# A change to a kernel

A Trainium2 kernel in Tile. Each change is traced through the code before it is run; then its result is given, and at the end why.

## The inputs

From the reference program:

~~~python
kernel_name = 'mk_xattn_ffn_d1_seqx_r2_9b4629'
~~~

The reference program's inputs, by name, type and shape:

~~~text
x: float32 [8, 1024, 512]
ctx_768: float32 [8, 64, 384]
L0_xattn_Wq: float32 [512, 512]
L0_xattn_Wk: float32 [384, 512]
L0_xattn_Wv: float32 [384, 512]
L0_xattn_Wo: float32 [512, 512]
L0_xattn_bo: float32 [512]
L0_ffn_w_gate: float32 [2048, 512]
L0_ffn_w_up: float32 [2048, 512]
L0_ffn_w_down: float32 [512, 2048]
~~~

## The kernel

This version passes the check below. Parts that the changes do not touch are left out, as marked.

~~~python
from contextlib import ExitStack
import concourse.bass as bass
import concourse.tile as tile
from concourse import mybir
from concourse.bass import ts
from concourse.masks import make_identity
from concourse._compat import with_exitstack
F32 = mybir.dt.float32
BF16 = mybir.dt.bfloat16
U16 = mybir.dt.uint16
FP8 = mybir.dt.float8e4
AF = mybir.ActivationFunctionType
ALU = mybir.AluOpType
AX = mybir.AxisListType
PSUM = bass.MemoryType.PSUM
ET = mybir.EngineType
ALL = {ET.PE, ET.Activation, ET.DVE, ET.Pool, ET.SP}
P = 128
HEADS = 8
EPS = 1e-5
CLIP = 1e-5
MAGIC = 12582912.0
# ... lines 23 to 37 left out
):
    nc = tc.nc
    B, S, D = x.shape
    L, C = context.shape[1:]
    FF = w_gate.shape[0]
    ND = D // P
    NC = C // P
    NF = FF // P
    NS = FF // 512
    BL = B * L
    NT = S // P
    NQ = NT // 2
    NU = B * NT
    LEAD = 6
    HALF = FF // 2
    assert D == 512 and L * 2 == P and D == HEADS * 64 and BL == 512
    const = ctx.enter_context(tc.tile_pool(name="const", bufs=1))
    apool = ctx.enter_context(tc.tile_pool(name="apool", bufs=1))
    small = ctx.enter_context(tc.tile_pool(name="small", bufs=4))
    fpool = ctx.enter_context(tc.tile_pool(name="fpool", bufs=2))
    psum = ctx.enter_context(tc.tile_pool(name="psum", bufs=1, space=PSUM))
    ctx.enter_context(tc.manual_schedule(engines=ALL))
    rounds = {"product": [6, 7], "bank": [0, 1, 2, 3, 4, 5], "x": [6], "z": [7], "y": [7]}
    def next_bank(kind, name):
        n = rounds[kind].pop(0)
        rounds[kind].append(n)
        return psum.tile([P, 512], F32, tag=f"bank_{n}", name=name)
    def product(name):
        return next_bank("product", name)
    def bank(name):
        return next_bank("bank", name)
    def transposed(name):
        return bank(name).rearrange("p (n m) -> p n m", n=ND)
    ident = const.tile([P, P], F32, name="ident")
    make_identity(nc, ident)
    magic = const.tile([P, 1], F32, name="magic")
    nc.vector.memset(magic, MAGIC)
    minus_magic = const.tile([P, 1], F32, name="minus_magic")
    nc.vector.memset(minus_magic, -MAGIC)
    neg_half = const.tile([P, 3], F32, name="neg_half")
    nc.gpsimd.memset(neg_half, -0.5)
    wq_t = const.tile([P, ND, D], F32, name="wq_t")
    wo_sb = const.tile([P, ND, D], F32, name="wo_sb")
    bo_sb = const.tile([P, D], F32, name="bo_sb")
    k_t = const.tile([P, ND, BL], F32, name="k_t")
    v_t = const.tile([P, ND, BL], F32, name="v_t")
    wg_t = const.tile([P, NF, ND // 2, P], U16, name="wg_t")
    arena = const.tile([P, 2 * ND * FF], BF16, name="arena")
# ... lines 86 to 92 left out
    )
    def every_other(pairs, e):
        return pairs.bitcast(FP8).rearrange("p (m e) -> p e m", e=2)[:, e]
    def in_chunks(whole):
        return whole.rearrange("q (c p e) -> q c e p", p=P, e=2)
    def as_chunks(row):
        return row.rearrange("q (c e p) -> q c e p", p=P, e=2)
    score_rooms = [const.tile([P, ND, 512], F32, name=f"score_w_{i}") for i in range(3)]
    value_rooms = [const.tile([P, ND, D], F32, name=f"value_w_{i}") for i in range(3)]
    x_room = const.tile([P, 12 * D], F32, name="x_room")
    ones = x_room[:, 10 * D :][:, :P]
    nc.vector.memset(ones, 1.0)
    ln_room = const.tile([P, 4 * D], F32, name="ln_room")
    room = const.tile([P, 6 * D * 2], F32, name="room")
    h_rooms = [room[:, ts(i, 2 * D)] for i in range(3)]
    hq_rooms = [room[:, 6 * D + i * D :][:, :D].bitcast(BF16) for i in range(2)]
# ... lines 109 to 112 left out
    LATE = NU - 10
# ... lines 114 to 116 left out
    w_step = const.tile([P, 3], F32, name="w_step")
    w_scale = const.tile([P, 3], F32, name="w_scale")
    x_in = x.rearrange("b (p q r) d -> b q p r d", p=P, q=NQ)
    x_out = out.rearrange("b (p q r) d -> b q p r d", p=P, q=NQ)
    x_tiles = {}
    def load_x(pair):
        t = x_room[:, ts(pair % 6, 2 * D)].rearrange("p (r d) -> p r d", r=2)
        nc.sync.dma_start(out=t, in_=x_in[pair // NQ, pair % NQ])
        x_tiles[pair] = t
    def x_tile(i):
        return x_tiles[i // 2][:, i % 2, :]
    at = 0
    def early(*shape):
        nonlocal at
        n = 2 * shape[0] * shape[1]
        t = arena[:, at : at + n].bitcast(F32).rearrange("p (n d) -> p n d", n=shape[0])
        at += n
        return t
# ... lines 135 to 139 left out
    def transpose_context(c):
        held["context", c] = pt = transposed(f"ctx_tp_{c}")
        for k in range(NC):
            n, d = (0, k) if c == NC else (1 + k, c)
            nc.tensor.transpose(pt[:, k, :], ctx_sb[:, n, ts(d, P)], ident)
    def copy_context(c, copy):
        frm = held["context", c][:, :NC, :]
        if c == NC:
            copy(ctx_t[:, :, : 2 * L], frm)
        else:
            copy(ctx_t[:, c, 2 * L :], frm.rearrange("p n m -> p (n m)"))
    early_cols, late_cols = slice(0, 2 * L), slice(2 * L, BL)
    def project_context(w_sb, j, cols, name):
        pm = bank(f"{name}_{j}")[:, : cols.stop - cols.start]
        for c in range(NC):
            nc.tensor.matmul(
                pm, lhsT=w_sb[:, c, ts(j, P)], rhs=ctx_t[:, c, cols],
                start=(c == 0), stop=(c == NC - 1),
            )
        held[name, j] = pm
    def copy_projected(to, j, cols, name, copy):
        copy(to[:, j, cols], held[name, j])
    def transpose_wq(j):
        held["wq", j] = pt = transposed(f"wq_tp_{j}")
        for n in range(ND):
            nc.tensor.transpose(pt[:, n, :], wq_sb[:, n, ts(j, P)], ident)
    def centre_wq(j):
        row = held["wq", j].rearrange("p n m -> p (n m)")
        st = small.tile([P, 6], F32, tag="st", name=f"st_wq_{j}")
        nc.vector.bn_stats(st, row)
        mv = small.tile([P, 2], F32, tag="mv", name=f"mv_wq_{j}", bufs=8)
        nc.vector.bn_aggr(mv, st)
        nc.vector.tensor_scalar(wq_t[:, j, :], row, mv[:, 0:1], 0.125, ALU.subtract, ALU.mult)
    score_w, value_w = {}, {}
    held = {}
    def score_products(two, c):
        for b in (2 * two, 2 * two + 1):
            score_w[b] = score_rooms[b % 3]
        pm = [bank(f"score_ps_{two}_{c}_{h}") for h in range(2)]
# ... lines 179 to 185 left out
        held["score", c] = pm
    def score_copies(two, c, h, copy):
        frm = held["score", c][h].rearrange("p (j b l) -> p b j l", j=ND, b=2)
        for b in range(2):
            to = score_w[2 * two + b][:, c, :].rearrange("p (j h l) -> p h j l", j=ND, h=2)
            copy(to[:, h], frm[:, b])
    def value_products(two, j):
        for b in (2 * two, 2 * two + 1):
            value_w[b] = value_rooms[b % 3]
        pm = [bank(f"value_ps_{two}_{j}_{h}") for h in range(2)]
        for h in range(2):
            rows = slice(64 * h, 64 * h + 64)
            nc.tensor.matmul(
                pm[h], lhsT=v_t[rows, j, ts(two, 2 * L)], rhs=wo_sb[rows, j, :],
                start=True, stop=True,
            )
        held["value", j] = pm
    def value_copies(two, j, h, copy):
        for b in range(2):
            to = value_w[2 * two + b][64 * h : 64 * h + 64, j, :]
            frm = held["value", j][h][64 * b : 64 * b + 64, :]
            if j == 0 and h == 0:
                nc.vector.tensor_tensor(to, frm, bo_sb[64 * b : 64 * b + 64, :], ALU.add)
            else:
                copy(to, frm)
    def mean_var(src, name, to=None):
        st = small.tile([P, 6], F32, tag="st", name=f"st_{name}")
        nc.vector.bn_stats(st, src)
        if to is None:
            to = small.tile([P, 2], F32, tag="mv", name=f"mv_{name}", bufs=8)
        nc.vector.bn_aggr(to, st)
        return to
    def inverse_std(var, name):
        n = var.shape[1]
        ve = small.tile([P, n], F32, tag=f"ve_{n}", name=f"ve_{name}")
        nc.gpsimd.tensor_scalar(ve, var, EPS, 1.0, ALU.add, ALU.mult)
        rs = small.tile([P, n], F32, tag=f"rs_{n}", name=f"rs_{name}", bufs=8)
        nc.gpsimd.tensor_tensor(rs, ve, neg_half[:, :n], ALU.pow)
        return rs
    def norm_stats(*tiles):
        tiles = [t for t in tiles if t]
        n = len(tiles)
        mv = small.tile([P, n, 2], F32, tag=f"mv_{n}", name=f"mv_{tiles[0].name}", bufs=8)
        for i, t in enumerate(tiles):
            t.x = x_tile(t.i)
            t.mv = mean_var(t.x, t.name, mv[:, i, :])
        rs = inverse_std(mv[:, :, 1], tiles[0].name)
        for i, t in enumerate(tiles):
            t.rs = rs[:, i : i + 1]
    def act_scale(am, steps, name, dq=None):
        step = small.tile([P, 1], F32, tag="step", name=f"step_{name}")
        nc.vector.tensor_scalar(step, am, CLIP, 1.0 / 127.0, ALU.max, ALU.mult)
        scale = small.tile([P, 1], F32, tag="scale", name=f"scale_{name}")
        nc.vector.reciprocal(scale, step)
        if dq is None:
            dq = small.tile([P, 2], F32, tag="dq", name=f"dq_{name}")
        n = steps.shape[1]
        nc.vector.tensor_scalar(dq[:, :n], steps, step, None, ALU.mult)
        return scale, dq
    def split(src, name, room):
        halves = apool.tile([P, 2, D], U16, tag=f"{room}2", name=f"split_{name}")
        nc.gpsimd.tensor_copy(halves, src.bitcast(U16).rearrange("p (d h) -> p h d", h=2))
        halves_t = apool.tile([P, 2 * ND, P], U16, tag=f"{room}2_t", name=f"split_t_{name}")
        nc.sync.dma_start_transpose(out=halves_t, in_=halves.rearrange("p h d -> p (h d)"))
        return halves_t
    def join(copy, halves_t, name):
        whole = apool.tile(
            [P, ND, P], F32, tag=f"{name[0]}_t", name=f"{name[0]}_t_{name}", bufs=2
        )
        copy(
            whole.rearrange("p c t -> p (c t)").bitcast(U16).rearrange("p (m h) -> p h m", h=2),
            halves_t.rearrange("p (h c) t -> p h (c t)", h=2),
        )
        return whole
    class Attention:
        def __init__(self, i):
            self.i, self.b, self.name = i, i // NT, f"a{i}"
        def transpose_x(self):
            self.x = x_tile(self.i)
            self.pt = transposed(f"x_tp_{self.name}")
            for c in range(ND):
                nc.tensor.transpose(self.pt[:, c, :], self.x[:, ts(c, P)], ident)
        def copy_x(self):
            self.x_t = apool.tile([P, ND, P], F32, tag="x_t", name=f"x_t_{self.name}", bufs=2)
            nc.scalar.copy(self.x_t, self.pt)
        def split_x(self):
            self.x = x_tile(self.i)
            self.x2_t = split(self.x, f"x_{self.name}", "x")
        def join_x(self):
            self.x_t = join(nc.scalar.copy, self.x2_t, f"x_{self.name}")
        def split_p(self, room="p"):
            self.p2_t = split(self.p.rearrange("p h l -> p (h l)"), f"p_{self.name}", room)
        def join_p(self, copy):
            self.p_t = join(copy, self.p2_t, f"p_{self.name}")
        def scores(self, chunks):
            if chunks[0] == 0:
                self.pm = product(f"scores_{self.name}")
            for c in chunks:
                nc.tensor.matmul(
                    self.pm, lhsT=self.x_t[:, c, :], rhs=score_w[self.b][:, c, :],
                    start=(c == 0), stop=(c == ND - 1),
                )
        def new_p(self):
            self.p = apool.tile([P, HEADS, L], F32, tag="p", name=f"p_{self.name}", bufs=2)
        def less_maximum(self, scores=None):
            if scores is None:
                scores = self.pm.rearrange("p (h l) -> p h l", h=HEADS)
                self.new_p()
            pm = scores
            mx = small.tile([P, HEADS], F32, tag="mx", name=f"mx_{self.name}")
            nc.vector.tensor_reduce(mx, pm, AX.X, ALU.max)
            nc.vector.tensor_tensor(
                self.p, pm, mx.unsqueeze(2).to_broadcast([P, HEADS, L]), ALU.subtract
            )
        def exponentials(self):
            nc.scalar.activation(self.p, self.p, AF.Exp, scale=self.rs)
        def sums(self):
            sm = small.tile([P, HEADS], F32, tag="sm", name=f"sm_{self.name}")
            nc.vector.tensor_reduce(sm, self.p, AX.X, ALU.add)
            self.rc = small.tile([P, HEADS], F32, tag="rc", name=f"rc_{self.name}")
            nc.vector.reciprocal(self.rc, sm)
        def probabilities(self):
            rc = self.rc.unsqueeze(2).to_broadcast([P, HEADS, L])
            nc.gpsimd.tensor_tensor(self.p, self.p, rc, ALU.mult)
        def transpose_p(self):
            self.pt = transposed(f"p_tp_{self.name}")
            p = self.p.rearrange("p h l -> p (h l)")
            for j in range(ND):
                nc.tensor.transpose(self.pt[:, j, :], p[:, ts(j, P)], ident)
        def copy_p(self):
            self.p_t = apool.tile([P, ND, P], F32, tag="p_t", name=f"p_t_{self.name}", bufs=2)
            nc.scalar.copy(self.p_t, self.pt)
        def output(self, chunks):
            if chunks[0] == 0:
                self.pm = product(f"attn_{self.name}")
            for j in chunks:
                nc.tensor.matmul(
                    self.pm, lhsT=self.p_t[:, j, :], rhs=value_w[self.b][:, j, :],
                    start=(j == 0), stop=(j == ND - 1),
                )
        def residual(self):
            nc.vector.tensor_tensor(self.x, self.pm, self.x, ALU.add)
    def block(w, i, j):
        return w[:, ts(i, 2), ts(j, 2 * P)]
    def weight_sums(w, sums, which=(1, 3, 2, 4)):
        w11, w12, w21, w22 = (block(w, i, j) for i in range(2) for j in range(2))
        for n in which:
            to, plus, less = {
                1: (sums[0], w12, w11), 2: (sums[1], w22, sums[0]),
                3: (w12, w22, w12), 4: (sums[2], w21, sums[1]),
            }[n]
            nc.gpsimd.tensor_tensor(to, plus, less, ALU.subtract)
    class Seven:
        def __init__(self, name, lefts, w, sums):
            self.name, self.lefts, self.w, self.sums, self.banks = name, lefts, w, sums, {}
        def left(self, t, i):
            return self.lefts[t][:, ts(i, 2), :]
        def add(self):
            p11, p12, p21, p22 = (self.left(t, i) for t in range(2) for i in range(2))
            s1, s2, s3, s4 = block_sums
            nc.gpsimd.tensor_tensor(s1, p21, p22, ALU.add)
            nc.gpsimd.tensor_tensor(s2, s1, p11, ALU.subtract)
            nc.gpsimd.tensor_tensor(s3, p11, p21, ALU.subtract)
            nc.gpsimd.tensor_tensor(s4, p12, s2, ALU.subtract)
        def product(self, which):
            s1, s2, s3, s4 = block_sums
            p, w, first = {
                "x1": (self.left(0, 0), block(self.w, 0, 0), True),
                "x2": (s2, self.sums[1], False),
                "x3": (s3, block(self.w, 0, 1), False),
                "x4": (self.left(1, 1), self.sums[2], False),
                "z1": (s1, self.sums[0], True),
                "z2": (s4, block(self.w, 1, 1), False),
                "y": (self.left(0, 1), block(self.w, 1, 0), True),
            }[which]
            if first:
                self.banks[which[0]] = next_bank(which[0], f"{which[0]}_{self.name}")
            pm = self.banks[which[0]][:, : 2 * P]
            for c in range(2):
                nc.tensor.matmul(
                    pm, lhsT=p[:, c, :], rhs=w[:, c, :], start=first and c == 0,
                    stop=c == 1, skip_group_check=not first,
                )
            return pm
    class Pair:
        def __init__(self, i):
            self.tiles = att[2 * i], att[2 * i + 1]
            self.b, self.name = self.tiles[0].b, f"pair{i}"
        def start_scores(self):
            lefts = [t.x_t for t in self.tiles]
            self.seven = Seven(f"s_{self.name}", lefts, score_w[self.b], score_sums)
        def start_output(self):
            lefts = [t.p_t for t in self.tiles]
            self.seven = Seven(f"o_{self.name}", lefts, value_w[self.b], value_sums)
# ... lines 380 to 382 left out
        }
        def scores(self, which):
            pm = self.seven.product(which)
            if which == "y":
                for t in self.tiles:
                    t.new_p()
            t, n = self.places[which]
            to = self.tiles[t].p.rearrange("p h l -> p (h l)")[:, ts(n, 2 * P)]
            if which in ("y", "x2", "z1", "x4"):
                return lambda: nc.scalar.copy(to, pm)
            return lambda: nc.vector.tensor_tensor(to, to, pm, ALU.add)
        def output(self, which):
            pm = self.seven.product(which)
            t, n = self.places[which]
            to = self.tiles[t].x[:, ts(n, 2 * P)]
            return lambda: nc.vector.tensor_tensor(to, to, pm, ALU.add)
    class FeedForward:
        def __init__(self, i):
            self.i, self.name = i, f"f{i}"
            self.last = i == NU - 1
        def normalise(self):
            self.ln = ln_room[:, ts(self.i % 2, D)]
            nc.vector.tensor_scalar(
                self.ln, self.x, self.mv[:, 0:1], self.rs, ALU.subtract, ALU.mult
            )
        def scale_x(self):
            am = small.tile([P, 1], F32, tag="am", name=f"am_x_{self.name}")
            nc.vector.tensor_reduce(am, self.ln, AX.X, ALU.max, apply_absolute_value=True)
            late = late_dq[:, ts(self.i % 8, 2)] if self.i >= LATE else None
            self.scale, self.dq = act_scale(am, w_step[:, 0:2], f"x_{self.name}", late)
        def quantise_x(self):
            self.round_x()
            self.shrink_x()
            self.turn_x()
        def round_x(self):
            nc.scalar.activation(self.ln, self.ln, AF.Identity, bias=magic, scale=self.scale)
        def shrink_x(self):
            self.xq = fpool.tile([P, D], BF16, tag="xq", name=f"xq_{self.name}", bufs=1)
            nc.gpsimd.tensor_scalar(
                as_chunks(self.xq), in_chunks(self.ln), -MAGIC, 1.0, ALU.add, ALU.mult
            )
        def turn_x(self):
            if self.i >= LATE:
                self.xq_t = late_xq_t[:, ts(self.i % 8, ND), :]
            else:
                self.xq_t = fpool.tile([P, ND, P], BF16, tag="xq_t", name=f"xq_t_{self.name}")
            nc.sync.dma_start_transpose(out=self.xq_t, in_=self.xq)
        def gate_up(self, s):
            if s == 0:
                self.h, self.ps = [], {}
                n = 4 if self.last else 2
                self.am = small.tile([P, n], F32, tag="am_h", name=f"am_h_{self.name}")
            if s % 2 == 0:
                self.h.append(h_rooms[(2 * self.i + s // 2) % 3])
            pg = bank(f"g_{self.name}_{s}")
            pu = bank(f"u_{self.name}_{s}")
            for ps, w_t in ((pg, wg_t), (pu, wu_t)):
                for c in range(ND):
                    rhs = w_t[:, ts(s, 4), c // 2, :].bitcast(FP8)
                    nc.tensor.matmul(
                        ps, lhsT=self.xq_t[:, c, :],
                        rhs=rhs.rearrange("p n (f e) -> p n e f", e=2)[:, :, c % 2],
                        start=(c == 0), stop=(c == ND - 1),
                    )
            self.ps[s] = pg, pu
        def intermediate(self, s):
            self.gated(s)
            self.largest(s)
        def gated(self, s):
            pg, pu = self.ps[s]
            h = self.h[s // 2]
            sg = ln_room[:, 2 * D + s % 2 * D :][:, :D]
            nc.scalar.activation(sg, pg, AF.Silu, scale=self.dq[:, 0:1])
            nc.vector.scalar_tensor_tensor(
                h[:, ts(s % 2, 512)], pu, self.dq[:, 1:2], sg, ALU.mult, ALU.mult
            )
        def largest(self, s):
            h = self.h[s // 2]
            if self.last:
                part = h[:, ts(s % 2, 512)]
                nc.vector.tensor_reduce(
                    self.am[:, s : s + 1], part, AX.X, ALU.max, apply_absolute_value=True
                )
            elif s % 2 == 1:
                nc.vector.tensor_reduce(
                    self.am[:, s // 2 : s // 2 + 1], h, AX.X, ALU.max, apply_absolute_value=True
                )
        def scale_h(self):
            am = small.tile([P, 1], F32, tag="am", name=f"am_{self.name}")
            nc.vector.tensor_reduce(am, self.am, AX.X, ALU.max)
            self.scale, self.dq = act_scale(am, w_step[:, 2:3], f"h_{self.name}")
        def quantise_h(self, i):
            self.hq_t = hq_t_rooms[self.i % 2]
            h, hq = self.h[i], hq_rooms[i]
            nc.scalar.activation(h, h, AF.Identity, bias=magic, scale=self.scale)
            nc.gpsimd.tensor_scalar(as_chunks(hq), in_chunks(h), -MAGIC, 1.0, ALU.add, ALU.mult)
            nc.sync.dma_start_transpose(out=self.hq_t[:, ts(i, NF // 2), :], in_=hq)
        def output(self):
            pm = product(f"down_{self.name}")
            for f in range(NF):
                nc.tensor.matmul(
                    pm, lhsT=self.hq_t[:, f, :], rhs=every_other(wd_t[:, f // 2, :], f % 2),
                    start=(f == 0), stop=(f == NF - 1),
                )
            nc.vector.scalar_tensor_tensor(
                self.x, pm, self.dq[:, 0:1], self.x, ALU.mult, ALU.add
            )
            pair = self.i // 2
            if self.i == NU - 2:
                nc.sync.dma_start(out=x_out[pair // NQ, pair % NQ][:, 0, :], in_=self.x)
            elif self.i % 2 == 1:
                nc.sync.dma_start(out=x_out[pair // NQ, pair % NQ], in_=x_tiles[pair])
        def quantise_h_last(self):
            self.hq_t = last_hq_t
            h = self.h[0]
            for q in range(2):
                nc.scalar.activation(
                    h[:, ts(q, 512)], h[:, ts(q, 512)], AF.Identity, bias=magic, scale=self.scale
                )
            nc.vector.tensor_scalar(self.h[1], self.h[1], self.scale, MAGIC, ALU.mult, ALU.add)
            nc.vector.tensor_scalar(
                as_chunks(hq_rooms[1]), in_chunks(self.h[1]), -MAGIC, 1.0, ALU.add, ALU.mult
            )
            for q in range(2):
                nc.gpsimd.tensor_scalar(
                    as_chunks(hq_rooms[0][:, ts(q, 512)]), in_chunks(h[:, ts(q, 512)]),
                    -MAGIC, 1.0, ALU.add, ALU.mult,
                )
            for i in (1, 0):
                nc.sync.dma_start_transpose(
                    out=self.hq_t[:, ts(i, NF // 2), :], in_=hq_rooms[i]
                )
        def output_last(self):
            pm = [product(f"down_{self.name}_{n}")[:, : D // 2] for n in range(2)]
            halves = list(range(NF // 2, NF)), list(range(NF // 2))
            for part in halves:
                for n in range(2):
                    for f in part:
                        rhs = every_other(wd_t[:, f // 2, ts(n, D // 2)], f % 2)
                        nc.tensor.matmul(
                            pm[n], lhsT=self.hq_t[:, f, :], rhs=rhs,
                            start=(f == halves[0][0]), stop=(f == halves[1][-1]),
                        )
            pair = self.i // 2
            for n in range(2):
                x = self.x[:, ts(n, D // 2)]
                nc.vector.scalar_tensor_tensor(x, pm[n], self.dq[:, 0:1], x, ALU.mult, ALU.add)
                nc.sync.dma_start(
                    out=x_out[pair // NQ, pair % NQ][:, 1, ts(n, D // 2)], in_=x
                )
    weights = [(w_gate, wg_t), (w_up, wu_t), (w_down, wd_t)]
    chunks = {}
# ... lines 535 to 549 left out
        chunks[i, c] = t
    sums = [small.tile([P, 4], F32, tag=f"wsum_{i}", name=f"wsum_{i}", bufs=1) for i in range(3)]
    unused = arena[:, 6 * NC * D :][:, :2048]
    def chunk_sum(n, on_scalar):
        i, c = divmod(n, 4)
        t, to = chunks[i, c], sums[i][:, c : c + 1]
        if on_scalar:
            nc.scalar.activation(unused, t, AF.Abs, accum_out=to)
        else:
            nc.vector.tensor_reduce(to, t, AX.X, ALU.add, apply_absolute_value=True)
    def weight_total(i):
        held["total", i] = small.tile([P, 1], F32, tag="wtot", name=f"wtot_{i}")
        nc.vector.tensor_reduce(held["total", i], sums[i], AX.X, ALU.add)
    def spread_total(i):
        held["mean", i] = pm = bank(f"wtot_ps_{i}")
        nc.tensor.matmul(pm[:, 0:1], lhsT=ones, rhs=held["total", i], start=True, stop=True)
    def weight_scale(i):
        nc.vector.tensor_scalar(
            w_step[:, i : i + 1], held["mean", i][:, 0:1], 1.0 / (FF * D), CLIP, ALU.mult, ALU.max
        )
        nc.vector.reciprocal(w_scale[:, i : i + 1], w_step[:, i : i + 1])
    rounded_by = {}
    def part(n):
        return chunks[n // 8, n % 8 // 2][:, ts(n % 2, 1024)]
    def round_half(n, where):
        scale = w_scale[:, n // 8 : n // 8 + 1]
        rounded_by[n] = where
        if where == "a":
            nc.scalar.activation(part(n), part(n), AF.Identity, bias=magic, scale=scale)
        else:
            engine = nc.vector if where == "v" else nc.gpsimd
            engine.tensor_scalar(part(n), part(n), scale, MAGIC, ALU.mult, ALU.add)
    def shrink_half(n):
        tag = ("x2", "p2", "x2_t", "p2_t")[n % 4]
        held["half", n] = wq = apool.tile([P, 2 * D], BF16, tag=tag, name=f"wq_{n}")
        if rounded_by[n] == "a":
            nc.gpsimd.tensor_scalar(wq, part(n), -MAGIC, 1.0, ALU.add, ALU.mult)
        else:
            held["half", n] = signs = wq[:, :D].bitcast(FP8)
            nc.scalar.activation(signs, part(n), AF.Sign, bias=minus_magic, saturate=False)
    def clip_half(n):
        wq = held["half", n]
        clipped = apool.tile([P, 2 * D], FP8, tag="clipped", name=f"clipped_{n}", bufs=2)
        held["half", n] = clipped
        nc.vector.tensor_scalar(clipped, wq, -1.0, 1.0, ALU.max, ALU.min, saturate=False)
    def turn_half(n):
        i, c, g = n // 8, n % 8 // 2, n % 2
        w_t = weights[i][1]
        if i < 2:
            to = w_t[:, 4 * c + 2 * g :][:, :2].rearrange("p n c f -> p (n c) f")
        else:
            to = w_t[:, ts(g, 4), ts(c, P)]
        nc.sync.dma_start_transpose(out=to, in_=held["half", n].bitcast(U16))
    att = [Attention(i) for i in range(NU)]
    ffn = [FeedForward(i) for i in range(NU)]
    both = list(range(ND // 2)), list(range(ND // 2, ND))
    every = list(range(ND))
    rows = context.rearrange("b l c -> (b l) c").rearrange("(n p) c -> p n c", p=P)
    first_loads = [
        (ctx_sb[:, :1, :], rows[:, :1, :]),
# ... lines 610 to 616 left out
    copies = {"a": nc.scalar.copy, "v": nc.vector.tensor_copy}
    def ffn_stats(part):
        f = ffn[0]
        if part == "a":
            f.x = x_tile(0)
            f.mv = mean_var(f.x, f.name)
        elif part == "b":
            f.rs = inverse_std(f.mv[:, 1:2], f.name)
        elif part == "c":
            f.normalise()
            f.scale_x()
        else:
            {"d": f.round_x, "e": f.shrink_x, "f": f.turn_x}[part]()
    def keep(table, i, value):
        table[i] = value
    means = {}
    kinds = {
        "load": lambda n: nc.sync.dma_start(out=first_loads[n][0], in_=first_loads[n][1]),
        "load_x": load_x,
        "chunk": load_chunk,
        "context": transpose_context,
        "copy_context": lambda c, e: copy_context(c, copies[e]),
        "wq": transpose_wq,
        "centre_wq": centre_wq,
        "k": lambda j: project_context(wk_sb, j, early_cols, "k"),
        "copy_k": lambda j, e: copy_projected(k_t, j, early_cols, "k", copies[e]),
        "v": lambda j: project_context(wv_sb, j, early_cols, "v"),
        "copy_v": lambda j, e: copy_projected(v_t, j, early_cols, "v", copies[e]),
        "k_late": lambda j: project_context(wk_sb, j, late_cols, "k_late"),
        "copy_k_late": lambda j, e: copy_projected(k_t, j, late_cols, "k_late", copies[e]),
        "v_late": lambda j: project_context(wv_sb, j, late_cols, "v_late"),
        "copy_v_late": lambda j, e: copy_projected(v_t, j, late_cols, "v_late", copies[e]),
        "score": lambda c: score_products(0, c),
        "score_copies": lambda c, e: score_copies(0, c, "va".index(e), copies[e]),
        "value": lambda j: value_products(0, j),
        "value_copies": lambda j, e: value_copies(0, j, "va".index(e), copies[e]),
        "mean_var": lambda i: keep(means, i, mean_var(x_tile(i), f"a{i}")),
# ... lines 654 to 663 left out
        "attend": lambda i: att[i].output(every),
        "residual": lambda i: att[i].residual(),
        "sum": lambda n, e: chunk_sum(n, e == "a"),
        "total": weight_total,
        "spread": spread_total,
        "scale": weight_scale,
        "round": round_half,
        "shrink": shrink_half,
        "clip": clip_half,
        "turn": turn_half,
        "ffn": ffn_stats,
    }
    order = """
        load.0 load.1 load.2 load.6 load_x.0 load.3 chunk.0 chunk.1 chunk.2 chunk.3 context.3
        load.4 load.5 copy_context.3.v load_x.1 chunk.4 k.2 k.0 copy_k.2.v k.1 copy_k.0.a k.3
        copy_k.1.v wq.1 copy_k.3.v wq.2 centre_wq.1 wq.3 context.1 context.2 copy_context.1.a
        context.0 centre_wq.2 copy_context.2.a transpose_x.0 copy_context.0.a copy_x.0
        centre_wq.3 wq.0 chunk.5 chunk.6 chunk.7 mean_var.0 load_x.2 v.1 centre_wq.0 v.0
        inverse_std.0 copy_v.1.a v.3 sum.0.a v_late.1 copy_v.3.v mean_var.1 copy_v.0.v
        inverse_std.1 score.3 sum.1.v score.1 score_copies.3.a k_late.0 score_copies.1.a
        score_copies.3.v sum.2.a score_copies.1.v copy_v_late.1.v copy_k_late.0.v score.0
        sum.3.a score.2 score_copies.0.v k_late.3 score_copies.2.v score_copies.2.a total.0
        score_copies.0.a spread.0 v_late.2 copy_k_late.3.a scale.0 round.0.v round.5.a
        round.6.g value.3 mean_var.3 round.4.g shrink.0 round.2.v v_late.3 inverse_std.3
        value_copies.3.a turn.0 value_copies.3.v round.3.a value.0 mean_var.2 sum.4.a scores.0
        value_copies.0.v inverse_std.2 copy_v_late.2.v sum.5.a round.1.v copy_v_late.3.v
        transpose_x.1 maximum.0 sum.6.a v.2 k_late.1 copy_v.2.a sum.7.v exp.0 v_late.0
        copy_x.1 value_copies.0.a scores.1 sums.0 shrink.1 total.1 copy_v_late.0.v
        probabilities.0 mean_var.5 shrink.2 turn.1 copy_k_late.1.v inverse_std.5 round.7.a
        mean_var.4 turn.2 transpose_p.0 transpose_x.2 shrink.3 maximum.1 value.2 copy_p.0
        chunk.8 copy_x.2 inverse_std.4 chunk.9 spread.1 value.1 clip.3 shrink.4 scale.1 turn.3
        scores.2 value_copies.2.a value_copies.1.v round.13.g turn.4 exp.1 shrink.5
        value_copies.2.v value_copies.1.a round.9.g clip.5 shrink.6 transpose_x.3 sums.1
        round.14.g turn.5 attend.0 copy_x.3 maximum.2 probabilities.1 round.12.a turn.6
        round.8.g sum.9.v exp.2 shrink.7 round.15.a scores.3 round.10.g shrink.8 clip.7
        chunk.10 sums.2 round.11.g turn.7 shrink.9 residual.0 probabilities.2 transpose_p.1
        ffn.a shrink.10 chunk.11 transpose_x.4 k_late.2 maximum.3 copy_p.1 copy_x.4 sum.10.v
        exp.3 attend.1 turn.9 shrink.11 turn.8 copy_k_late.2.a sums.3 turn.11 sum.8.v sum.11.a
        probabilities.3 transpose_p.2 turn.10 scores.4 shrink.12 copy_p.2 total.2 residual.1
        shrink.13 clip.12 turn.12 transpose_x.5 maximum.4 shrink.14 spread.2 turn.13 copy_x.5
        scale.2 shrink.15 attend.2 round.21.a round.17.v turn.14 round.16.g clip.15 exp.4
        load_x.3 round.20.g round.22.v turn.15 shrink.16 sums.4 round.18.g transpose_p.3
        turn.16 shrink.17 residual.2 scores.5 ffn.b copy_p.3 round.19.g turn.17 mean_var.6
        shrink.18 probabilities.4 ffn.c turn.18 shrink.19 attend.3 inverse_std.6 round.23.g
        shrink.20 turn.19 maximum.5 ffn.d turn.20 shrink.21 exp.5 transpose_p.4 residual.3
        ffn.e transpose_x.6 copy_p.4 clip.21 ffn.f copy_x.6 sums.5 attend.4 shrink.22 turn.21
        probabilities.5 shrink.23 turn.22 turn.23 residual.4
    """
    for entry in order.split():
        kind, n, *on = entry.split(".")
        kinds[kind](int(n) if n.isdigit() else n, *on)
    load_x(4)
    weight_sums(score_w[1], score_sums)
    weight_sums(value_w[0], value_sums, (1, 2))
    def quantised(k):
        if k < NU - 11:
            return [k + 1]
        late = {11: [10, 9], 10: [8], 9: [7], 8: [6, 5], 6: [4, 3], 5: [2], 4: [1]}
        return [NU - i for i in late.get(NU - k, [])]
    def downs(k):
        late = NU - 7
        if k < late:
            return [k - 1] if k > 0 else []
        return {late: [], NU - 1: [NU - 3, NU - 2], NU: [NU - 1]}.get(k, [k - 2])
    pairs = [Pair(i) for i in range(NU // 2)]
    FIRST = NT // 2
    for k in range(NU + 1):
        f = ffn[k] if k < NU else None
        quant, extra = ([ffn[i] for i in quantised(k)] + [None, None])[:2]
        alone = att[k + LEAD] if k < 2 else None
        even = k % 2 == 0
        after = att[k + LEAD + 2] if k + LEAD + 2 < NU else None
        scored = pairs[(k + LEAD) // 2] if even and FIRST <= (k + LEAD) // 2 < NU // 2 else None
        soft = pairs[(k + LEAD - 1) // 2] if not even and FIRST <= (k + LEAD - 1) // 2 < NU // 2 else None
        joined = pairs[(k + LEAD - 2) // 2] if even and FIRST <= (k + LEAD - 2) // 2 < NU // 2 else None
        done = pairs[(k + 3) // 2] if not even and 3 <= k < NU - 6 else None
        if k == NU - 6:
            done = pairs[-1]
        if k == 0:
            prev = att[LEAD - 1]
            prev.transpose_p()
            prev.copy_p()
            att[LEAD + 1].transpose_x()
            norm_stats(att[LEAD + 1], quant, after)
        elif (k == 1 or even and k != 2 or k > NU - 6) and k != NU - 6 and quant:
            norm_stats(quant, extra, after)
        b, at = divmod(k + LEAD + 2, NT)
        rounding = [0, 1] if k > 0 and f else []
        def round_next(n):
            for i in rounding[:n]:
                ffn[k - 1].quantise_h(i)
            del rounding[:n]
# ... lines 756 to 758 left out
        if after and even and k != 2:
            after.split_x()
        def part(which):
            if scored:
                return scored.scores(which)
            return done.output(which) if done else lambda: None
# ... lines 765 to 838 left out
        if scored:
            t = scored.tiles[0]
            t.less_maximum(t.p)
        if f:
            f.largest(1)
        if extra:
            extra.normalise()
        if not even and 5 + k // 2 < NU // 2:
            load_x(5 + k // 2)
        if f:
            f.gate_up(2)
            f.intermediate(2)
        part("x4")()
        if after and even:
            after.join_x()
        if scored:
            t = scored.tiles[1]
            t.less_maximum(t.p)
        if extra:
            extra.scale_x()
        if f:
            f.gate_up(3)
            f.gated(3)
        if k in (0, 2):
            att[LEAD + k // 2].join_p(nc.gpsimd.tensor_copy)
        if joined and k < NU - 6:
            joined.tiles[1].join_p(nc.gpsimd.tensor_copy)
        if quant and not early:
            quant.quantise_x()
        if soft:
            soft.tiles[0].join_p(nc.scalar.copy)
            soft.tiles[1].split_p("px"[k == NU - 7])
            if k == NU - 7:
                soft.tiles[1].join_p(nc.gpsimd.tensor_copy)
        if even and 2 <= k < NU - 6 or k == NU - 7:
            following = pairs[(k + 5) // 2]
            following.start_output()
            following.seven.add()
        elif not even and k < NU - 8:
            following = pairs[(k + LEAD + 1) // 2]
            following.start_scores()
            following.seven.add()
        if extra:
            extra.quantise_x()
        if k == NU - 7:
            norm_stats(ffn[k + 3], ffn[k + 4])
        ready = list(scored.tiles) if scored else [att[LEAD + 1]] if k == 1 else []
        if ready:
            nc.scalar.preload_act_table(AF.Exp)
            for t in ready:
                t.exponentials()
            nc.scalar.preload_act_table(AF.Silu)
        if f:
            f.largest(3)
        if k == 1:
            alone.sums()
            alone.probabilities()
            alone.split_p()
        if after and even:
            att[after.i + 1].split_x()
        if at == 0 and 0 < k and b < B:
            weight_sums(score_w[b], score_sums)
        if f:
            f.scale_h()
            if f.last:
                f.quantise_h_last()
        if k + LEAD < NU:
            two, at = divmod(k + LEAD, 2 * NT)
            if two + 1 < B // 2:
                if 8 <= at < 12:
                    score_products(two + 1, at - 8)
                    for h in range(2):
                        score_copies(two + 1, at - 8, h, nc.scalar.copy)
                elif 12 <= at:
                    value_products(two + 1, at - 12)
                    for h in range(2):
                        value_copies(two + 1, at - 12, h, nc.scalar.copy)
        for i in downs(k):
            if i == NU - 1:
                ffn[i].output_last()
            else:
                ffn[i].output()
_INS = [
    "x", "ctx_768", "L0_xattn_Wq", "L0_xattn_Wk", "L0_xattn_Wv", "L0_xattn_Wo", "L0_xattn_bo",
    "L0_ffn_w_gate", "L0_ffn_w_up", "L0_ffn_w_down",
]
_OUTS = [((8, 1024, 512), "float32")]
def kernel(**inputs):
    import numpy as _np
# ... lines 928 to 930 left out
    from concourse.bass_utils import run_bass_kernel_spmd as _run
    nc = _bacc.Bacc("TRN2", target_bir_lowering=False, num_devices=1)
    arrays, args = {}, []
    for name in _INS:
        a = _np.ascontiguousarray(inputs[name])
        arrays[f"in_{name}_dram"] = a
        args.append(nc.dram_tensor(f"in_{name}_dram", a.shape, _mybir.dt.from_np(a.dtype), kind="ExternalInput").ap())
    for i, (shape, dtype) in enumerate(_OUTS):
        dt = _mybir.dt.from_np(_np.dtype(dtype))
        args.append(nc.dram_tensor(f"out_{i}_dram", shape, dt, kind="ExternalOutput").ap())
# ... lines 941 to 946 left out
~~~

## The check

Each version is built for the chip and then run in the instruction-level simulator with its race detector on. The run must end, and the outputs must be finite and agree with the reference within bounds. A version can fail by a data race, a semaphore race, a deadlock, NaN or inf, wrong values, a read of memory that it has not written, or a refusal by the build. The simulator fills memory that was never written with NaN and refuses most reads of bytes that still belong to an earlier tile. Tile gives a tile its slot at its first write; tiles of one tag take their slots in the order in which the code first writes them, while other ready work may be reordered; a deadlock over slots is found when the kernel is built.

## Change 1, to the kernel above

~~~diff
--- before.py
+++ after.py
@@ -57,7 +57,7 @@
     fpool = ctx.enter_context(tc.tile_pool(name="fpool", bufs=2))
     psum = ctx.enter_context(tc.tile_pool(name="psum", bufs=1, space=PSUM))
     ctx.enter_context(tc.manual_schedule(engines=ALL))
-    rounds = {"product": [6, 7], "bank": [0, 1, 2, 3, 4, 5], "x": [6], "z": [7], "y": [7]}
+    rounds = {"product": [6, 7], "bank": [0, 1, 2, 3, 4], "weights": [5], "x": [6], "z": [7], "y": [7]}
     def next_bank(kind, name):
         n = rounds[kind].pop(0)
         rounds[kind].append(n)
@@ -70,6 +70,8 @@
         return bank(name).rearrange("p (n m) -> p n m", n=ND)
     ident = const.tile([P, P], F32, name="ident")
     make_identity(nc, ident)
+    ident_b = const.tile([P, P], BF16, name="ident_b")
+    nc.vector.tensor_copy(ident_b, ident)
     magic = const.tile([P, 1], F32, name="magic")
     nc.vector.memset(magic, MAGIC)
     minus_magic = const.tile([P, 1], F32, name="minus_magic")
@@ -150,13 +152,18 @@
             copy(ctx_t[:, c, 2 * L :], frm.rearrange("p n m -> p (n m)"))
     early_cols, late_cols = slice(0, 2 * L), slice(2 * L, BL)
     def project_context(w_sb, j, cols, name):
-        pm = bank(f"{name}_{j}")[:, : cols.stop - cols.start]
+        new = product if (name, j) in (("k_late", 0), ("k_late", 3)) else bank
+        pm = new(f"{name}_{j}")[:, : cols.stop - cols.start]
         for c in range(NC):
             nc.tensor.matmul(
                 pm, lhsT=w_sb[:, c, ts(j, P)], rhs=ctx_t[:, c, cols],
                 start=(c == 0), stop=(c == NC - 1),
             )
         held[name, j] = pm
+    def keep_busy(n):
+        pm = product("busy")
+        for _ in range(n):
+            nc.tensor.matmul(pm[:, :P], lhsT=ones, rhs=ones, start=True, stop=True)
     def copy_projected(to, j, cols, name, copy):
         copy(to[:, j, cols], held[name, j])
     def transpose_wq(j):
@@ -242,21 +249,17 @@
         n = steps.shape[1]
         nc.vector.tensor_scalar(dq[:, :n], steps, step, None, ALU.mult)
         return scale, dq
-    def split(src, name, room):
-        halves = apool.tile([P, 2, D], U16, tag=f"{room}2", name=f"split_{name}")
-        nc.gpsimd.tensor_copy(halves, src.bitcast(U16).rearrange("p (d h) -> p h d", h=2))
-        halves_t = apool.tile([P, 2 * ND, P], U16, tag=f"{room}2_t", name=f"split_t_{name}")
-        nc.sync.dma_start_transpose(out=halves_t, in_=halves.rearrange("p h d -> p (h d)"))
-        return halves_t
-    def join(copy, halves_t, name):
-        whole = apool.tile(
-            [P, ND, P], F32, tag=f"{name[0]}_t", name=f"{name[0]}_t_{name}", bufs=2
-        )
-        copy(
-            whole.rearrange("p c t -> p (c t)").bitcast(U16).rearrange("p (m h) -> p h m", h=2),
-            halves_t.rearrange("p (h c) t -> p h (c t)", h=2),
-        )
-        return whole
+    def turn_chunks(to, chunks, name, copy):
+        n = len(chunks)
+        pt = bank(f"turn_tp_{name}").bitcast(BF16)[:, : n * P].rearrange("p (n m) -> p n m", n=n)
+        for c, chunk in enumerate(chunks):
+            nc.tensor.transpose(pt[:, c, :], chunk, ident_b)
+        copy(to, pt)
+    later = []
+    def turn_now():
+        for turn in later:
+            turn()
+        later.clear()
     class Attention:
         def __init__(self, i):
             self.i, self.b, self.name = i, i // NT, f"a{i}"
@@ -269,14 +272,15 @@
             self.x_t = apool.tile([P, ND, P], F32, tag="x_t", name=f"x_t_{self.name}", bufs=2)
             nc.scalar.copy(self.x_t, self.pt)
         def split_x(self):
-            self.x = x_tile(self.i)
-            self.x2_t = split(self.x, f"x_{self.name}", "x")
+            pass
         def join_x(self):
-            self.x_t = join(nc.scalar.copy, self.x2_t, f"x_{self.name}")
-        def split_p(self, room="p"):
-            self.p2_t = split(self.p.rearrange("p h l -> p (h l)"), f"p_{self.name}", room)
-        def join_p(self, copy):
-            self.p_t = join(copy, self.p2_t, f"p_{self.name}")
+            self.transpose_x()
+            self.copy_x()
+        def split_p(self, room=None):
+            pass
+        def join_p(self, copy=None):
+            self.transpose_p()
+            self.copy_p()
         def scores(self, chunks):
             if chunks[0] == 0:
                 self.pm = product(f"scores_{self.name}")
@@ -426,7 +430,9 @@
                 self.xq_t = late_xq_t[:, ts(self.i % 8, ND), :]
             else:
                 self.xq_t = fpool.tile([P, ND, P], BF16, tag="xq_t", name=f"xq_t_{self.name}")
-            nc.sync.dma_start_transpose(out=self.xq_t, in_=self.xq)
+            chunks = [self.xq[:, ts(c, P)] for c in range(ND)]
+            to = self.xq_t
+            later.append(lambda: turn_chunks(to, chunks, f"xq_{self.name}", nc.scalar.copy))
         def gate_up(self, s):
             if s == 0:
                 self.h, self.ps = [], {}
@@ -476,7 +482,9 @@
             h, hq = self.h[i], hq_rooms[i]
             nc.scalar.activation(h, h, AF.Identity, bias=magic, scale=self.scale)
             nc.gpsimd.tensor_scalar(as_chunks(hq), in_chunks(h), -MAGIC, 1.0, ALU.add, ALU.mult)
-            nc.sync.dma_start_transpose(out=self.hq_t[:, ts(i, NF // 2), :], in_=hq)
+            chunks = [hq[:, ts(f, P)] for f in range(NF // 2)]
+            to, copy = self.hq_t[:, ts(i, NF // 2), :], (nc.scalar.copy, nc.vector.tensor_copy)[i]
+            later.append(lambda: turn_chunks(to, chunks, f"hq_{self.name}_{i}", copy))
         def output(self):
             pm = product(f"down_{self.name}")
             for f in range(NF):
@@ -509,8 +517,10 @@
                     -MAGIC, 1.0, ALU.add, ALU.mult,
                 )
             for i in (1, 0):
-                nc.sync.dma_start_transpose(
-                    out=self.hq_t[:, ts(i, NF // 2), :], in_=hq_rooms[i]
+                turn_chunks(
+                    self.hq_t[:, ts(i, NF // 2), :],
+                    [hq_rooms[i][:, ts(f, P)] for f in range(NF // 2)], f"hq_{self.name}_{i}",
+                    (nc.scalar.copy, nc.vector.tensor_copy)[i],
                 )
         def output_last(self):
             pm = [product(f"down_{self.name}_{n}")[:, : D // 2] for n in range(2)]
@@ -585,21 +595,37 @@
         if rounded_by[n] == "a":
             nc.gpsimd.tensor_scalar(wq, part(n), -MAGIC, 1.0, ALU.add, ALU.mult)
         else:
-            held["half", n] = signs = wq[:, :D].bitcast(FP8)
-            nc.scalar.activation(signs, part(n), AF.Sign, bias=minus_magic, saturate=False)
+            nc.scalar.activation(wq, part(n), AF.Sign, bias=minus_magic)
     def clip_half(n):
-        wq = held["half", n]
-        clipped = apool.tile([P, 2 * D], FP8, tag="clipped", name=f"clipped_{n}", bufs=2)
-        held["half", n] = clipped
-        nc.vector.tensor_scalar(clipped, wq, -1.0, 1.0, ALU.max, ALU.min, saturate=False)
+        pass
     def turn_half(n):
         i, c, g = n // 8, n % 8 // 2, n % 2
         w_t = weights[i][1]
+        wq = held["half", n]
+        pt = next_bank("weights", f"w_tp_{n}").bitcast(BF16)
         if i < 2:
-            to = w_t[:, 4 * c + 2 * g :][:, :2].rearrange("p n c f -> p (n c) f")
+            src = wq.rearrange("q (r k p e) -> q r k e p", r=2, k=ND // 2, e=2)
+            pt = pt.rearrange("p (r k e f) -> p r k e f", r=2, k=ND // 2, e=2)
+            for r in range(2):
+                for k in range(ND // 2):
+                    for e in range(2):
+                        nc.tensor.transpose(pt[:, r, k, e, :], src[:, r, k, e, :], ident_b)
+            to = w_t[:, 4 * c + 2 * g :][:, :2].rearrange("p n c f -> p (n c f)")
+            to = to.bitcast(FP8).rearrange("p (x f e) -> p x f e", x=2 * (ND // 2), e=2)
+            pt = pt.rearrange("p r k e f -> p (r k) e f")
         else:
-            to = w_t[:, ts(g, 4), ts(c, P)]
-        nc.sync.dma_start_transpose(out=to, in_=held["half", n].bitcast(U16))
+            src = wq.rearrange("q (k p e) -> q k e p", k=4, e=2)
+            pt = pt.rearrange("p (k e d) -> p k e d", k=4, e=2)
+            for k in range(4):
+                for e in range(2):
+                    nc.tensor.transpose(pt[:, k, e, :], src[:, k, e, :], ident_b)
+            to = w_t.rearrange("p f d -> p (f d)").bitcast(FP8)
+            to = to.rearrange("p (f d e) -> p f d e", f=NF // 2, e=2)
+            to = to[:, ts(g, 4), ts(c, P), :]
+        for e in range(2):
+            nc.vector.tensor_scalar(
+                to[:, :, :, e], pt[:, :, e, :], -1.0, 1.0, ALU.max, ALU.min, saturate=False
+            )
     att = [Attention(i) for i in range(NU)]
     ffn = [FeedForward(i) for i in range(NU)]
     both = list(range(ND // 2)), list(range(ND // 2, ND))
@@ -633,6 +659,7 @@
     kinds = {
         "load": lambda n: nc.sync.dma_start(out=first_loads[n][0], in_=first_loads[n][1]),
         "load_x": load_x,
+        "busy": keep_busy,
         "chunk": load_chunk,
         "context": transpose_context,
         "copy_context": lambda c, e: copy_context(c, copies[e]),
@@ -674,14 +701,14 @@
         "ffn": ffn_stats,
     }
     order = """
-        load.0 load.1 load.2 load.6 load_x.0 load.3 chunk.0 chunk.1 chunk.2 chunk.3 context.3
-        load.4 load.5 copy_context.3.v load_x.1 chunk.4 k.2 k.0 copy_k.2.v k.1 copy_k.0.a k.3
+        load.0 load.1 load.2 load.6 load_x.0 load.3 chunk.0 chunk.1 chunk.2 chunk.3 busy.7 context.3
+        load.4 load.5 copy_context.3.v load_x.1 chunk.4 busy.8 k.2 k.0 copy_k.2.v k.1 copy_k.0.a k.3
         copy_k.1.v wq.1 copy_k.3.v wq.2 centre_wq.1 wq.3 context.1 context.2 copy_context.1.a
         context.0 centre_wq.2 copy_context.2.a transpose_x.0 copy_context.0.a copy_x.0
-        centre_wq.3 wq.0 chunk.5 chunk.6 chunk.7 mean_var.0 load_x.2 v.1 centre_wq.0 v.0
+        k_late.0 centre_wq.3 wq.0 chunk.5 chunk.6 chunk.7 mean_var.0 load_x.2 v.1 centre_wq.0 v.0 copy_k_late.0.v
         inverse_std.0 copy_v.1.a v.3 sum.0.a v_late.1 copy_v.3.v mean_var.1 copy_v.0.v
-        inverse_std.1 score.3 sum.1.v score.1 score_copies.3.a k_late.0 score_copies.1.a
-        score_copies.3.v sum.2.a score_copies.1.v copy_v_late.1.v copy_k_late.0.v score.0
+        inverse_std.1 score.3 copy_v_late.1.v sum.1.v score.1 score_copies.3.a score_copies.1.a
+        score_copies.3.v sum.2.a score_copies.1.v score.0
         sum.3.a score.2 score_copies.0.v k_late.3 score_copies.2.v score_copies.2.a total.0
         score_copies.0.a spread.0 v_late.2 copy_k_late.3.a scale.0 round.0.v round.5.a
         round.6.g value.3 mean_var.3 round.4.g shrink.0 round.2.v v_late.3 inverse_std.3
@@ -703,15 +730,16 @@
         shrink.13 clip.12 turn.12 transpose_x.5 maximum.4 shrink.14 spread.2 turn.13 copy_x.5
         scale.2 shrink.15 attend.2 round.21.a round.17.v turn.14 round.16.g clip.15 exp.4
         load_x.3 round.20.g round.22.v turn.15 shrink.16 sums.4 round.18.g transpose_p.3
-        turn.16 shrink.17 residual.2 scores.5 ffn.b copy_p.3 round.19.g turn.17 mean_var.6
-        shrink.18 probabilities.4 ffn.c turn.18 shrink.19 attend.3 inverse_std.6 round.23.g
-        shrink.20 turn.19 maximum.5 ffn.d turn.20 shrink.21 exp.5 transpose_p.4 residual.3
-        ffn.e transpose_x.6 copy_p.4 clip.21 ffn.f copy_x.6 sums.5 attend.4 shrink.22 turn.21
+        turn.16 shrink.17 residual.2 scores.5 ffn.b copy_p.3 round.19.g turn.17
+        shrink.18 probabilities.4 ffn.c turn.18 shrink.19 attend.3 round.23.g
+        shrink.20 turn.19 maximum.5 mean_var.6 inverse_std.6 ffn.d turn.20 shrink.21 transpose_p.4 copy_p.4 exp.5
+        residual.3 ffn.e transpose_x.6 clip.21 ffn.f copy_x.6 sums.5 attend.4 shrink.22 turn.21
         probabilities.5 shrink.23 turn.22 turn.23 residual.4
     """
     for entry in order.split():
         kind, n, *on = entry.split(".")
         kinds[kind](int(n) if n.isdigit() else n, *on)
+    rounds["bank"].append(5)
     load_x(4)
     weight_sums(score_w[1], score_sums)
     weight_sums(value_w[0], value_sums, (1, 2))
@@ -913,6 +941,7 @@
                     value_products(two + 1, at - 12)
                     for h in range(2):
                         value_copies(two + 1, at - 12, h, nc.scalar.copy)
+        turn_now()
         for i in downs(k):
             if i == NU - 1:
                 ffn[i].output_last()
~~~

### Trace

1. Hunks in order.
 - `rounds`: "bank" becomes banks 0-4, and a new "weights" round holds bank 5.
 - `ident_b`, a bf16 [128,128] tile, is added.
 - `project_context` takes `product` banks for k_late 0 and 3; `keep_busy` issues matmuls of `ones` into a product bank.
 - `split`/`join` go; `turn_chunks` (PE transposes into a bank, then a copy), the list `later` and `turn_now` come in.
 - `join_x`/`join_p` now transpose on TensorE; `split_x`/`split_p` become empty.
 - `turn_x` and `quantise_h` append a closure to `later` instead of issuing a DMA transpose; `quantise_h_last` calls `turn_chunks` at once.
 - `shrink_half`, `clip_half` and `turn_half` write bf16, transpose into bank 5, and clip into the weight tiles.
 - `kinds` gains "busy", and `order` is rearranged.
 - After the order loop, `rounds["bank"].append(5)`.
 - One `turn_now()` is placed before `for i in downs(k)`.

2. Banks. Does the weight turn fit its bank? `bank_5` is [128,512] fp32, so `.bitcast(BF16)` gives 1024 slots. For i < 2, r, k, e make 2*2*2 = 8 transposes of 128, which is 1024; the w_down branch has 4*2 = 8 as well. A hidden-layer turn has NF // 2 = 8 chunks (HALF is 1024), and an x turn has 4 chunks, so 512 slots. Each transpose writes a contiguous even run of 128 slots starting on a 4-byte boundary, the form in which the Trainium skill says each 2-byte transpose element lands at its own address. The sizes agree.

3. `keep_busy`. Who writes `ones` before busy.7? `nc.vector.memset(ones, 1.0)` precedes the order loop, and `ones` lies in columns 10*D to 10*D+128 of `x_room`. `load_x` uses `pair % 6`, and of pairs 0 to 5, pair 5 alone covers those columns; order.split() loads pairs 0 to 3, then `load_x(4)`. The bytes are still ones when read. Two busy calls plus two k_late products shift the product round by four, which keeps the parity of banks 6 and 7.

4. Weight halves. Does a slot in "x2","p2","x2_t","p2_t" get rewritten before its turn? Tile n+4 reuses the slot of n. In the order, turn.4 is before shrink.8, turn.5 before shrink.9, turn.6 before shrink.10, turn.7 before shrink.11, turn.8 before shrink.12. Each wait is met by an instruction placed earlier. Values: `AF.Sign` with bias -MAGIC gives -1, 0 or 1, and the final max/min clips the Pool path; `clip_half` becoming empty loses nothing, because `turn_half` itself applies `-1.0, 1.0, ALU.max, ALU.min`.

5. Deferred hidden turns. At iteration k, `ffn[k - 1].quantise_h(i)` appends two closures, `turn_now()` runs them, and only then does `downs(k)` give [k-1] for a k before the late range. Example k = 1: hq_t of ffn[0] is filled, then `ffn[0].output()` reads it. At k = NU, `quantise_h_last` was run directly at k = NU-1, so output_last has its tile. This path holds.

6. Deferred x turns in the steady loop. `quantised(k)` gives [k + 1], so the turn of ffn[k+1] runs at the end of iteration k and `gate_up(0)` of ffn[k+1] follows in iteration k+1. For k = 0 it is ffn[1]; for k = 20 it is ffn[21]. Both are written before use. Where two are quantised, `xq` has bufs=1: the second Pool write waits for the first tile's TensorE turn, which is queued at the end of the iteration. That turn needs the first `shrink_x`, not the second, and no TensorE work printed between them needs Pool work after the second. No cycle is visible there, though lines 765-838 are left out.

7. The first tile is not produced in the loop. Who turns ffn[0]? `quantised` never returns 0. Its path is the order: "ffn.d", "ffn.e", "ffn.f", with `"f": f.turn_x`. `turn_x` now creates `self.xq_t = fpool.tile([P, ND, P], BF16, tag="xq_t", ...)` and ends with `later.append(...)`. Before the change this line was `nc.sync.dma_start_transpose(out=self.xq_t, in_=self.xq)`, issued on the spot.

8. Is `later` drained between the order loop and the first feed-forward? After the order loop come `rounds["bank"].append(5)`, `load_x(4)` and two `weight_sums`. None calls `turn_now`. The hunk offsets check this: the order hunk ends with the new file 28 lines ahead (27 at its start, plus one line for the append), and the last hunk begins at -913,+941, also 28. So no added line sits among the omitted lines 765-838 or anywhere else between them. The one call is near the end of the k body.

9. Trip k = 0. `f = ffn[0]`. The printed body has `if f: f.gate_up(2)` and later `f.gate_up(3)`, both before `turn_now()`. In them `nc.tensor.matmul(ps, lhsT=self.xq_t[:, c, :], ...)` runs for c = 0..3. The only writer of that `xq_t` is the `copy(to, pt)` inside the closure, still sitting in `later`. Tile derives dependencies from accesses in trace order, so the later copy is ordered after these reads, not before them. The reads therefore meet a tile with no earlier write and no slot from a first write.

10. Could other bytes serve by chance? `xq_t` has two slots in `fpool`, and ffn[0]'s is the first such tile; nothing else with the tag "xq_t" is printed before it. The memory is unwritten. LATE = NU - 10 is above 0, so the `late_xq_t` branch does not apply. The fault needs no particular timing.

11. Weighing. The banks, `ones`, weight slots and hidden-layer turns close. The missing drain before k = 0 is certain on every schedule: ffn[0]'s gate and up matmuls read their stationary operand before anything writes it. It should surface as a read of never-written memory, either when the tile is resolved or in the simulator; a build refusal, a stall over the slot, or NaN are less likely faces of the same fault. The forecast is failure by an unwritten read.

Verdict before the run: it reads memory that it has not written, or goes out of bounds (chance of passing: 4 in 100).

### Result

The version deadlocked.

~~~text
DeadlockException: Deadlock detected!
Tile p_a9_1344 (needed by I-1390, InstTensorCopy from kernel.py::396) is waiting for a slot of tag 'p' of pool 'apool' (bufs=2); all of that tag's slots are held by p_a7_1199, p_a8_1343.
If the tiles on a line above must be live at the same time, raise bufs= for their tag or give some of them another tag.
  line 970, in kernel: with _tile.TileContext(nc) as tc:
~~~

## Trying a fix

At k = 2 `Pair.scores` first writes p_a9 while p_a7 and p_a8 hold both 'p' slots. The old `split_p` copied a7 out at k = 1; now it passes, and `join_p` reads p_a7 only after `f.gate_up(3)` at k = 2. Its transposes queue behind gate matmuls whose banks need Silu, and ScalarE is stuck before that. The odd tile of every later pair, joined one iteration late, has the same fault. Each must be turned where its `split_p` stood; a third slot costs 2 KiB and `p_t` is free there. Two `later` slips need mending too: ffn[0]'s turn is never drained before k = 0 (steps 7 to 9), and `quantise_h_last` overwrites `hq_rooms` before ffn[NU-2]'s turns read them.

~~~diff
--- before.py
+++ after.py
@@ -740,4 +740,5 @@
         kind, n, *on = entry.split(".")
         kinds[kind](int(n) if n.isdigit() else n, *on)
+    turn_now()
     rounds["bank"].append(5)
     load_x(4)
@@ -888,15 +889,11 @@
             f.gate_up(3)
             f.gated(3)
-        if k in (0, 2):
-            att[LEAD + k // 2].join_p(nc.gpsimd.tensor_copy)
-        if joined and k < NU - 6:
-            joined.tiles[1].join_p(nc.gpsimd.tensor_copy)
+        if k == 0:
+            att[LEAD].join_p()
         if quant and not early:
             quant.quantise_x()
         if soft:
             soft.tiles[0].join_p(nc.scalar.copy)
-            soft.tiles[1].split_p("px"[k == NU - 7])
-            if k == NU - 7:
-                soft.tiles[1].join_p(nc.gpsimd.tensor_copy)
+            soft.tiles[1].join_p()
         if even and 2 <= k < NU - 6 or k == NU - 7:
             following = pairs[(k + 5) // 2]
@@ -922,5 +919,5 @@
             alone.sums()
             alone.probabilities()
-            alone.split_p()
+            alone.join_p()
         if after and even:
             att[after.i + 1].split_x()
@@ -930,4 +927,5 @@
             f.scale_h()
             if f.last:
+                turn_now()
                 f.quantise_h_last()
         if k + LEAD < NU:
~~~

Both p tiles of a pair are now read before the next pair's first write, and both `p_t` slots are free after `part("x4")`. The two added drains put ffn[0]'s turn before its gate matmuls and ffn[NU-2]'s turns before the rewrite of `hq_rooms`. The risk lies in left-out lines: a5's output must precede the turn of a7 at k = 1, and the `x_t` joins there may hide another slot wait. A pass is more likely than not. Chance of passing: 66 in 100.

The patched version passed the check.

The run confirms that the slot cycle is gone and the outputs agree; the patched version was not run on a chip. Neither added `turn_now()` was tested alone. "Every later pair" is false: `if k == NU - 7` already joined the last pair's odd tile at once. That a5's output comes first rested on left-out lines. The patch cures the fault and gives up the distance between softmax and turn for odd tiles; no printed line reads `joined` any more, though lines 765 to 838 are left out.

## Why change 1 failed

The rule is that a tile waiting for a slot of its tag needs the last use of an earlier holder, here a read, to be reachable without it. It comes from the check's text and the message. Before the change, the Pool copy into `halves` was the last read of p, and the late `join_p` read only `halves_t`.

A second rule concerns the list `later`. Tile orders accesses as the code traces them, so a deferred closure counts where it is run, not where it is appended. ffn[0]'s `xq_t` would have been read before any write. At k = NU - 1, `quantise_h_last` would have written `hq_rooms` first, and the turns of ffn[NU - 2] would then have read the last tile's values; `hq_rooms` are views of one tile, `room`, so no slot wait stood in the way. The DMA transposes, issued on the spot, had kept both orders. The build stopped before either could show, and no run showed them separately.

On a chip. The build stops while the instructions are being ordered, so no program exists and nothing reaches a chip.

The trace in hindsight. No step visited tag "p". Step 1 noted "`split_x`/`split_p` become empty" but listed neither the reads that vanished nor the tiles they released. The printed lines `alone.split_p()`, `if k in (0, 2)` and `bufs=2` on "p" would have shown the overlap. Step 6 tested slot pressure only for `xq`, and steps 2 to 4 looked at banks, the bytes of `ones` and the weight slots.

Steps 7 to 9 hold and describe a second fault, which the patched version mends with `turn_now()` after the order loop; its failure was never shown. Step 5 followed `hq_t` at the end of the loop but passed over the closures still waiting when `quantise_h_last` writes `hq_rooms`, so its "This path holds" is false, and so is step 11 where it says that the hidden-layer turns close.

Step 11 ranked the unwritten read first without weighing a slot deadlock elsewhere. The check states that such a deadlock is found when the kernel is built, before the simulator runs.

To carry over. When a change empties a helper that copied a tile out early and makes the later step read the tile itself, recount the live tiles of that tile's tag against `bufs`, from the new last read back to the next tiles' first writes. When it defers work into a list, find the drain before each read of the result and before each rewrite of the source.
